# A change to a kernel

A Trainium2 kernel in Tile for eight cores. Each change is traced through the code before it is run; then its result is given, and at the end why.

## The inputs

From the reference program:

~~~python
kernel_name = 'mk_recurrent_d1_jaxref_r8_c84225'
_drawn_inputs = setup_float32
def setup_float32(seed: int=0):
    np.random.seed(seed)
    _w = jnp.asarray
    def _L0_attn_setup():
        import jax, jax.numpy as jnp
        import numpy as np
        H = 16
        EPS = 1e-12
        def _l2norm(t):
            n = jnp.sqrt(jnp.sum(t * t, axis=-1, keepdims=True))
            return t / jnp.maximum(n, EPS)
        key = jax.random.key(0)
        ks = jax.random.split(key, 7)
        B, L, D = (2, 256, 128)
        s = 0.02
        return {'x': jax.random.normal(ks[0], (B, L, D), dtype=jnp.float32), 'Wq': jax.random.normal(ks[1], (D, D), dtype=jnp.float32) * s, 'Wk': jax.random.normal(ks[2], (D, D), dtype=jnp.float32) * s, 'Wv': jax.random.normal(ks[3], (D, D), dtype=jnp.float32) * s, 'Wo': jax.random.normal(ks[4], (D, D), dtype=jnp.float32) * s, 'Wb': jax.random.normal(ks[5], (D, H), dtype=jnp.float32) * s, 'bb': jnp.zeros((H,), dtype=jnp.float32)}
    _L0_attn_in = _L0_attn_setup()
    def _L0_ffn_setup():
        import jax, jax.numpy as jnp
        import numpy as np
        B, S, D, F, E = (8, 128, 128, 512, 8)
        EPS = 1e-05
        key = jax.random.key(0)
        ks = jax.random.split(key, 4)
        s = 0.02
        return {'input_features': jax.random.normal(ks[0], (B, S, D), jnp.float32), 'centroids': jax.random.normal(ks[1], (E, D), jnp.float32) * 0.1, 'ln_g': jnp.ones((E, D), jnp.float32), 'ln_b': jnp.zeros((E, D), jnp.float32), 'w1': jax.random.normal(ks[2], (E, D, F), jnp.float32) * s, 'b1': jnp.zeros((E, F), jnp.float32), 'w2': jax.random.normal(ks[3], (E, F, D), jnp.float32) * s, 'b2': jnp.zeros((E, D), jnp.float32)}
    _L0_ffn_in = _L0_ffn_setup()
    _d = {'L0_attn_x': _L0_attn_in['x'], 'L0_attn_Wq': _L0_attn_in['Wq'], 'L0_attn_Wk': _L0_attn_in['Wk'], 'L0_attn_Wv': _L0_attn_in['Wv'], 'L0_attn_Wo': _L0_attn_in['Wo'], 'L0_attn_Wb': _L0_attn_in['Wb'], 'L0_attn_bb': _L0_attn_in['bb'], 'L0_ffn_centroids': _L0_ffn_in['centroids'], 'L0_ffn_ln_g': _L0_ffn_in['ln_g'], 'L0_ffn_ln_b': _L0_ffn_in['ln_b'], 'L0_ffn_w1': _L0_ffn_in['w1'], 'L0_ffn_b1': _L0_ffn_in['b1'], 'L0_ffn_w2': _L0_ffn_in['w2'], 'L0_ffn_b2': _L0_ffn_in['b2']}
    _x0 = _d['L0_attn_x']
    _d['L0_attn_x'] = jax.random.normal(jax.random.fold_in(jax.random.key(0), 1), (8, 512, 128), dtype=_x0.dtype)
    del _x0
    return _d
def setup_float32(seed=0):
    import zlib
    import numpy as np
    out = dict(_drawn_inputs(seed))
    spreads = {'L0_attn_bb': (0.0, 0.746),
     'L0_ffn_ln_g': (1.0, 0.6),
     'L0_ffn_ln_b': (0.0, 0.8),
     'L0_ffn_b1': (0.0, 0.8),
     'L0_ffn_b2': (0.0, 0.586)}
    factors = {'L0_attn_Wb': 5.661, 'L0_ffn_centroids': 3.4, 'L0_ffn_w1': 6.354, 'L0_ffn_w2': 4.988}
    for name, (base, spread) in spreads.items():
        noise = np.random.default_rng([zlib.crc32(name.encode()), seed]).standard_normal(out[name].shape)
        drawn = base * np.exp(spread * noise) if base else spread * noise
        out[name] = jnp.asarray(drawn.astype(out[name].dtype))
    for name, factor in factors.items():
        out[name] = (out[name] * factor).astype(out[name].dtype)
    return out
def setup_inputs():
    return {k: jnp.asarray(v).astype(jnp.bfloat16) for k, v in setup_float32(0).items()}
~~~

## The kernel

This version passes the check below.

~~~python
import numpy as np
import ml_dtypes
import concourse.bass as bass
from concourse import mybir
from concourse.replica_groups import PhysicalAddress, get_dma_mask_from_physical, logical_to_physical_core_id
F32 = mybir.dt.float32
BF = mybir.dt.bfloat16
FH = mybir.dt.float16
I32 = mybir.dt.int32
I16 = mybir.dt.int16
ALU = mybir.AluOpType
ACT = mybir.ActivationFunctionType
AX = mybir.AxisListType
EPS = 1e-5
NT = 4
NE = 8
CAP = 112
HACT = (0, 3, 4, 7)
WARM = (6, 36)
ORDER = [
    3, 0, 1, 10, 229, 223, 4, 15, 5, 16, 6, 2, 17, 11, 7, 18, 8, 12, 19, 9, 86, 57, 58, 85, 13, 59, 90, 64,
    89, 14, 60, 88, 93, 87, 75, 61, 20, 92, 65, 62, 91, 76, 63, 21, 22, 23, 97, 77, 24, 94, 66, 95, 25, 103,
    26, 70, 96, 27, 67, 28, 104, 107, 29, 68, 30, 102, 108, 113, 31, 69, 32, 33, 105, 106, 34, 35, 71, 83, 98,
    36, 109, 37, 38, 72, 39, 84, 110, 111, 114, 40, 73, 41, 99, 42, 43, 112, 44, 118, 45, 46, 47, 48, 49, 50,
    138, 119, 150, 151, 140, 120, 139, 122, 152, 74, 124, 161, 160, 78, 153, 126, 142, 157, 154, 79, 123, 162,
    125, 158, 159, 147, 127, 121, 148, 51, 52, 53, 54, 149, 55, 56, 100, 141, 173, 101, 115, 116, 155, 129,
    117, 174, 128, 156, 80, 244, 137, 245, 143, 131, 81, 233, 134, 237, 246, 230, 82, 247, 130, 224, 136, 133,
    178, 231, 144, 235, 132, 175, 135, 211, 179, 239, 168, 187, 176, 202, 212, 215, 199, 170, 213, 216, 177,
    203, 180, 225, 248, 188, 226, 200, 240, 227, 166, 241, 232, 189, 228, 236, 242, 164, 243, 181, 145, 190,
    234, 201, 191, 146, 167, 214, 238, 169, 217, 192, 171, 218, 250, 182, 249, 254, 204, 163, 165, 221, 251,
    219, 193, 183, 205, 194, 185, 252, 206, 197, 172, 253, 198, 209, 195, 207, 184, 220, 208, 196, 222, 210,
    186
]
BANKS = [
    0, 1, 3, 2, 4, 5, 7, 6, 1, 1, 7, 6, 5, 3, 0, 3, 4, 2, 1, 6, 0, 2, 3, 4, 4, 1, 5, 3, 5, 7, 7, 2, 0, 6, 2,
    6, 1, 1, 5, 3, 7, 3, 0, 2, 1
]
ASSIGN = {106: 'V', 131: 'V', 132: 'V', 136: 'V', 142: 'V', 143: 'G', 159: 'V', 160: 'G', 161: 'V', 162: 'V', 164: 'G',
          165: 'G', 168: 'G', 169: 'G', 180: 'G', 253: 'V'}
def input_shard_spec():
    return {"L0_attn_x": (("core_a", "core_b", "hbm"), None, None)}
def _consts():
    p = np.arange(128)
    bf = {}
    bf["center"] = np.eye(128) - 1.0 / 128
    bf["triu"] = p[:, None] <= p[None, :]
    bf["row01"] = np.repeat((p[:, None] < 2), 128, axis=1)
    cb = np.zeros((128, 32))
    cb[0] = np.tile(512 * (np.arange(8) - 4), 4)
    cb[1] = -1
    bf["cbase"] = cb
    bf["bones"] = p[:, None] // 8 == p[None, :] // 8
    bf["bones32"] = (p[:, None] // 8) % 4 == np.arange(32)[None, :] // 8
    bf["bones16"] = p[:, None] // 8 == np.arange(16).reshape(4, 4).T.reshape(1, 16)
    bf["causal"] = p[:, None] % 32 <= np.arange(32)[None, :]
    f32 = {}
    f32["eps"] = np.repeat(np.array([[EPS, EPS * EPS]]), 128, axis=0)
    f32["hm4"] = (p[:, None] // 8) % 4 == np.arange(4)[None, :]
    f32["sidx"] = p[:, None] + 512 * (np.arange(8)[None, :] - 4)
    return bf, f32
def _pack(nc, pool):
    bf, f32 = _consts()
    off, cols, o = {}, [], 0
    for d, dt, npdt in ((f32, F32, np.float32), (bf, BF, ml_dtypes.bfloat16)):
        for k, v in d.items():
            raw = np.ascontiguousarray(np.asarray(v, dtype=np.float32).astype(npdt)).view(np.uint16)
            off[k] = (o, raw.shape[1], dt)
            o += raw.shape[1]
            cols.append(raw)
    dram = nc.inline_tensor(np.ascontiguousarray(np.concatenate(cols, axis=1)).view(ml_dtypes.bfloat16), name="consts")
    t = pool.tile([128, o], BF, name="consts_sb")
    return dram, t, {k: (t[:, a:a + n].bitcast(F32) if dt == F32 else t[:, a:a + n]) for k, (a, n, dt) in off.items()}
class _Bank:
    count = 0
    def __init__(self, pool, dt, idx):
        self.pool, self.dt, self.idx, self.t = pool, dt, idx, None
    def __getitem__(self, key):
        if self.t is None:
            b = BANKS[self.idx]
            self.t = self.pool.tile([128, 512 if self.dt == F32 else 1024], self.dt, tag=f"b{b}", name=f"p{self.idx}", bufs=1)
        return self.t[key]
def kernel(tc, ins, outs):
    nc = tc.nc
    out = outs[0]
    V, S, G, T = nc.vector, nc.scalar, nc.gpsimd, nc.tensor
    x_d = ins["L0_attn_x"]
    ops, ALTS = [], {}
    pid = nc.sync.partition_id()
    nbank = [0]
    with tc.sbuf_pool(name="sb", bufs=1) as sb, tc.psum_pool(name="ps", bufs=1) as pp:
        def op(fn):
            ops.append(fn)
        def opx(**alts):
            alts = {k: v if isinstance(v, tuple) else (0.0, v) for k, v in alts.items()}
            ALTS[len(ops)] = {k: v[0] for k, v in alts.items()}
            ops.append(alts[ASSIGN.get(len(ops), next(iter(alts)))][1])
        def bank(dt=F32):
            nbank[0] += 1
            return _Bank(pp, dt, nbank[0] - 1)
        def tile(shape, dt, name):
            return sb.tile(shape, dt, name=name)
        def r4(ap):
            return ap.rearrange("p (i d) -> p i d", i=NT)
        op(lambda: S.preload_act_table_set("natural_log_exp_and_others"))
        ones = tile([128, 128], BF, "ones")
        op(lambda: V.memset(ones[:], 1.0))
        ident = tile([128, 128], BF, "ident")
        op(lambda: G.affine_select(out=ident[:], in_=ones[:], compare_op=ALU.is_equal, fill=0.0, base=0, pattern=[[-1, 128]], channel_multiplier=1))
        xt = tile([128, NT, 128], BF, "xt")
        op(lambda: nc.sync.dma_start(out=xt[:], in_=x_d[0, :, :].rearrange("(p i) d -> p i d", i=NT)))
        cent = tile([8, 128], BF, "cent")
        op(lambda: nc.scalar.dma_start(out=cent[:], in_=ins["L0_ffn_centroids"][:, :]))
        cdram, ctile, C = _pack(nc, sb)
        op(lambda: nc.sync.dma_start(out=ctile[:], in_=cdram[:, :]))
        W = {}
        for k, eng in (("Wq", nc.scalar), ("Wk", nc.sync), ("Wv", nc.scalar)):
            W[k] = tile([128, 128], BF, k)
            op(lambda k=k, eng=eng: eng.dma_start(out=W[k][:], in_=ins["L0_attn_" + k][:, :]))
        wb = tile([128, 16], BF, "wb")
        op(lambda: nc.sync.dma_start(out=wb[:], in_=ins["L0_attn_Wb"][:, :]))
        gb = tile([16, 128], BF, "gb")
        b1b = tile([128, 512], BF, "b1b")
        bb = tile([128, 16], BF, "bb")
        b2b = tile([128, NE, 128], BF, "b2b")
        op(lambda: V.memset(bb[:], 0.0))
        op(lambda: G.dma_start(out=gb[0:8, :], in_=ins["L0_ffn_ln_g"][:, :]))
        op(lambda: G.dma_start(out=gb[8:16, :], in_=ins["L0_ffn_ln_b"][:, :]))
        op(lambda: nc.scalar.dma_start(out=b1b[0:8, :], in_=ins["L0_ffn_b1"][:, :]))
        op(lambda: nc.sync.dma_start(out=bb[0:1, :], in_=ins["L0_attn_bb"][:].unsqueeze(0)))
        w1 = [tile([128, 4, 512], BF, f"w1_{i}") for i in range(2)]
        w2 = [tile([128, 4, 4, 128], BF, f"w2_{i}") for i in range(2)]
        srow = tile([128, 512], FH, "srow")
        sloth = tile([128, NT], FH, "sloth")
        sdram = nc.dram_tensor("slots", [512], FH, kind="Internal")
        pd = bank()
        for n, m in ((4, WARM[0]), (1, WARM[1])):
            for _ in range(m):
                op(lambda n=n: T.matmul(pd[:, 0:128 * n], ones[:], ones[:].unsqueeze(1).broadcast_to([128, n, 128]), start=True, stop=True))
        every = tile([128, 8, 512], BF, "every")
        rank = tile([128, NT, 8], I32, "rank")
        op(lambda: G.iota(rank[:], pattern=[[0, NT], [-1, 8]], base=7, channel_multiplier=0))
        iota = tile([128, 8, CAP], I16, "iota")
        op(lambda: G.iota(iota[:], pattern=[[512, 8], [1, CAP]], base=-2048, channel_multiplier=0))
        pc = bank(BF)
        op(lambda: T.transpose(pc[:, 0:8], cent[:], ident[0:8, 0:8]))
        cTb = tile([128, 8], BF, "cTb")
        op(lambda: V.tensor_copy(cTb[:], pc[:, 0:8]))
        pcc = bank()
        op(lambda: T.matmul(pcc[:, 0:8], C["center"], cTb[:], start=True, stop=True))
        cT = tile([128, 16], BF, "cT")
        op(lambda: V.tensor_copy(cT[:, 0:8], pcc[:, 0:8]))
        op(lambda: V.tensor_tensor(cT[:, 8:16], pcc[:, 0:8], cT[:, 0:8], op=ALU.subtract))
        pxt = bank(BF)
        op(lambda: [T.transpose(pxt[:, i * 128:(i + 1) * 128], xt[:, i, :], ident[:]) for i in range(NT)])
        xT = tile([128, 512], BF, "xT")
        opx(S=(.478, lambda: S.copy(xT[:], pxt[:, 0:512])), V=(.33, lambda: V.tensor_copy(xT[:], pxt[:, 0:512])))
        pa = bank()
        def f_aff():
            r = []
            for i in range(NT):
                r.append(T.matmul(pa[:, i * 8:i * 8 + 8], xT[:, i * 128:(i + 1) * 128], cT[:, 0:8], start=True, stop=False))
                r.append(T.matmul(pa[:, i * 8:i * 8 + 8], xT[:, i * 128:(i + 1) * 128], cT[:, 8:16], start=False, stop=True))
            return r
        op(f_aff)
        key = tile([128, NT, 8], F32, "key")
        op(lambda: V.scalar_tensor_tensor(key[:].bitcast(I32), pa[:, 0:32].bitcast(I32).rearrange("p (i e) -> p i e", e=8), -8, rank[:],
                                          op0=ALU.bitwise_and, op1=ALU.bitwise_or))
        amax = tile([128, NT], F32, "amax")
        op(lambda: V.reduce_max(amax[:], key[:], axis=AX.X))
        oh = tile([128, NT, 8], BF, "oh")
        op(lambda: V.tensor_tensor(oh[:], key[:], amax[:].unsqueeze(2).broadcast_to([128, NT, 8]), op=ALU.is_equal))
        ohf = oh[:].rearrange("p i e -> p (i e)")
        pcum = bank()
        op(lambda: T.matmul(pcum[:, 0:32], C["row01"], C["cbase"], start=True, stop=True, skip_group_check=True))
        def f_cum():
            r = [T.matmul(pcum[:, 0:32], C["triu"], ohf, start=False, stop=True, skip_group_check=True)]
            for k in range(1, NT):
                r.append(T.matmul(pcum[:, 8 * k:32], ones[:], ohf[:, 0:32 - 8 * k], start=False, stop=True, skip_group_check=True))
            return r
        op(f_cum)
        tmp = tile([128, NT, 8], F32, "tmp")
        op(lambda: V.tensor_tensor(tmp[:], pcum[:, 0:32].rearrange("p (i e) -> p i e", e=8), oh[:], op=ALU.mult))
        slot = tile([128, NT], F32, "slot")
        op(lambda: V.reduce_sum(slot[:], tmp[:], axis=AX.X))
        op(lambda: V.tensor_copy(sloth[:], slot[:]))
        for i in range(2):
            op(lambda i=i: nc.sync.dma_start(out=w1[i][:], in_=ins["L0_ffn_w1"][4 * i:4 * i + 4].rearrange("e d f -> d e f")))
            if i == 0:
                op(lambda: nc.sync.dma_start(out=w2[0][:], in_=ins["L0_ffn_w2"][0:4].rearrange("e (p c) d -> p e c d", c=4)))
        op(lambda: nc.sync.dma_start(out=sdram[:].rearrange("(p i) -> p i", i=NT), in_=sloth[:]))
        op(lambda: nc.sync.dma_start(out=w2[1][:], in_=ins["L0_ffn_w2"][4:8].rearrange("e (p c) d -> p e c d", c=4)))
        op(lambda: nc.sync.dma_start(out=srow[:], in_=sdram[:].unsqueeze(0).broadcast_to([128, 512])))
        op(lambda: nc.sync.dma_start(out=b2b[:].rearrange("p e d -> p (e d)"), in_=ins["L0_ffn_b2"][:, :].flatten().unsqueeze(0).broadcast_to([128, 1024])))
        W["Wo"] = tile([128, 128], BF, "Wo")
        op(lambda: nc.sync.dma_start(out=W["Wo"][:], in_=ins["L0_attn_Wo"][:, :]))
        pcnt = bank()
        op(lambda: [T.matmul(pcnt[:, 0:8], ones[:], oh[:, i, :], start=(i == 0), stop=(i == NT - 1)) for i in range(NT)])
        cnt = tile([128, 1], I32, "cnt")
        op(lambda: V.reduce_max(cnt[:], pcnt[:, 0:8], axis=AX.X))
        st = tile([128, NT, 6], F32, "st")
        mv = tile([128, NT, 2], F32, "mv")
        for i in range(NT):
            op(lambda i=i: V.bn_stats(st[:, i, :], xt[:, i, :]))
        for i in range(NT):
            op(lambda i=i: V.bn_aggr(mv[:, i, :], st[:, i, :]))
        ln0, ln1, rr = tile([128, NT], F32, "ln0"), tile([128, NT], F32, "ln1"), tile([128, NT], F32, "rr")
        for s in (slice(0, 2), slice(2, 4)):
            op(lambda s=s: S.activation(ln0[:, s], mv[:, s, 1], ACT.Ln, bias=C["eps"][:, 0:1]))
            op(lambda s=s: S.activation(rr[:, s], ln0[:, s], ACT.Exp, scale=-0.5))
        op(lambda: S.activation(ln1[:], mv[:, :, 1], ACT.Ln, bias=C["eps"][:, 1:2], scale=1.0 + EPS))
        alpha = tile([128, NT], F32, "alpha")
        ia = tile([128, NT], F32, "ia")
        op(lambda: V.tensor_tensor(alpha[:], amax[:], rr[:], op=ALU.mult))
        op(lambda: S.activation(ia[:], alpha[:], ACT.Exp, scale=-1.0))
        op(lambda: V.tensor_scalar(ia[:], ia[:], 1.0, 1e30, op0=ALU.add, op1=ALU.min))
        op(lambda: V.reciprocal(alpha[:], ia[:]))
        xn = tile([128, NT, 128], BF, "xn")
        nmr = tile([128, NT], F32, "nmr")
        op(lambda: V.scalar_tensor_tensor(nmr[:, 2:4], mv[:, 2:4, 0], -1.0, rr[:, 2:4], op0=ALU.mult, op1=ALU.mult))
        for i in range(NT):
            on_v = (.223, lambda i=i: V.tensor_scalar(xn[:, i, :], xt[:, i, :], mv[:, i, 0:1], rr[:, i:i + 1], op0=ALU.subtract, op1=ALU.mult))
            if i < 2:
                opx(V=on_v)
            else:
                opx(S=(.33, lambda i=i: S.activation(xn[:, i, :], xt[:, i, :], ACT.Identity, bias=nmr[:, i:i + 1], scale=rr[:, i:i + 1])), V=on_v)
        xnT = tile([128, 512], BF, "xnT")
        for i in range(0, NT, 2):
            pxn = bank(BF)
            for q in range(2):
                op(lambda i=i, q=q, pxn=pxn: T.transpose(pxn[:, q * 128:(q + 1) * 128], xn[:, i + q, :], ident[:]))
            def f_xnT(f, i=i, pxn=pxn):
                return f(xnT[:].rearrange("p (t i) -> p i t", i=NT)[:, i:i + 2, :], pxn[:, 0:256].rearrange("p (i t) -> p i t", i=2))
            opx(S=(.264, lambda f=f_xnT: f(S.copy)), V=(.33, lambda f=f_xnT: f(V.tensor_copy)))
        ratio = tile([128, NT], F32, "ratio")
        op(lambda: V.tensor_tensor(ratio[:], ln1[:], ln0[:], op=ALU.subtract))
        op(lambda: S.activation(ratio[:], ratio[:], ACT.Exp, scale=-0.5))
        xna = tile([128, NT, 128], BF, "xna")
        op(lambda: G.tensor_tensor(xna[:], xn[:], ia[:].unsqueeze(2).broadcast_to([128, NT, 128]), op=ALU.mult))
        pg = bank(BF)
        op(lambda: T.transpose(pg[:, 0:16], gb[:, :], ident[0:16, 0:16]))
        gbT = tile([128, 16], F32, "gbT")
        op(lambda: V.tensor_copy(gbT[:], pg[:, 0:16]))
        P = tile([128, NT, NE * CAP], BF, "P")
        for i in range(NT):
            op(lambda i=i: V.tensor_scalar(P[:, i, :], iota[:].rearrange("p e s -> p (e s)"), slot[:, i:i + 1], ratio[:, i:i + 1], op0=ALU.is_equal, op1=ALU.mult))
        xg = tile([128, NE, CAP], BF, "xg")
        pgx = [bank(), bank()]
        for i in range(NT):
            for q in range(2):
                op(lambda i=i, q=q: T.matmul(pgx[q][:, 0:4 * CAP], xn[:, i, :], P[:, i, q * 4 * CAP:(q + 1) * 4 * CAP], start=(i == 0), stop=(i == NT - 1)))
        for e in range(NE):
            def f_xg(on_act, e=e, px=pgx[e // 4]):
                src = px[:, (e % 4) * CAP:(e % 4 + 1) * CAP]
                if on_act:
                    return S.activation(xg[:, e, :], src, ACT.Identity, bias=gbT[:, 8 + e:9 + e], scale=gbT[:, e:e + 1])
                return V.tensor_scalar(xg[:, e, :], src, gbT[:, e:e + 1], gbT[:, 8 + e:9 + e], op0=ALU.mult, op1=ALU.add)
            opx(S=(.33, lambda f=f_xg: f(True)), V=(.305, lambda f=f_xg: f(False)))
        fq, fk = bank(), bank()
        qn, kn = tile([128, 512], BF, "qn"), tile([128, 512], BF, "kn")
        sqq, sqk = tile([128, 512], BF, "sqq"), tile([128, 512], BF, "sqk")
        op(lambda: T.matmul(fk[:], W["Wk"][:], xnT[:], start=True, stop=True))
        op(lambda: T.matmul(fq[:], W["Wq"][:], xnT[:], start=True, stop=True))
        opx(S=(.478, lambda: S.copy(kn[:], fk[:])), V=(.6, lambda: V.tensor_copy(kn[:], fk[:])))
        opx(S=(.478, lambda: S.copy(qn[:], fq[:])), V=(.6, lambda: V.tensor_copy(qn[:], fq[:])))
        opx(S=(.478, lambda: S.activation(sqk[:], kn[:], ACT.Square)), V=(.335, lambda: V.tensor_tensor(sqk[:], kn[:], kn[:], op=ALU.mult)),
            G=(1.1, lambda: G.tensor_tensor(sqk[:], kn[:], kn[:], op=ALU.mult)))
        opx(S=(.478, lambda: S.activation(sqq[:], qn[:], ACT.Square)), V=(.335, lambda: V.tensor_tensor(sqq[:], qn[:], qn[:], op=ALU.mult)),
            G=(1.1, lambda: G.tensor_tensor(sqq[:], qn[:], qn[:], op=ALU.mult)))
        pq2, pk2 = bank(), bank()
        rq = tile([128, 512], F32, "rq")
        op(lambda: T.matmul(pq2[:], C["bones"], sqq[:], start=True, stop=True))
        op(lambda: S.activation(rq[:], pq2[:], ACT.Ln))
        op(lambda: S.activation(rq[:], rq[:], ACT.Exp, scale=-0.5))
        op(lambda: [T.matmul(pk2[:, i * 16:(i + 1) * 16], sqk[:, i * 128:(i + 1) * 128], C["bones16"], start=True, stop=True) for i in range(NT)])
        rk = tile([128, 64], F32, "rk")
        op(lambda: S.activation(rk[:], pk2[:, 0:64], ACT.Ln))
        op(lambda: S.activation(rk[:], rk[:], ACT.Exp, scale=-0.5))
        pv, pb = bank(), bank()
        def f_beta():
            r = []
            for i in range(NT):
                r.append(T.matmul(pb[:, i * 16:(i + 1) * 16], xnT[:, i * 128:(i + 1) * 128], wb[:].rearrange("p (g j) -> p j g", j=4), start=True, stop=False))
                r.append(T.matmul(pb[:, i * 16:(i + 1) * 16], C["row01"], bb[:].rearrange("p (g j) -> p j g", j=4), start=False, stop=True))
            return r
        op(f_beta)
        op(lambda: [T.matmul(pv[:, i * 128:(i + 1) * 128], xnT[:, i * 128:(i + 1) * 128], W["Wv"][:].rearrange("p (g j d) -> p j d g", j=4, d=8), start=True, stop=True) for i in range(NT)])
        bs = tile([128, 64], F32, "bs")
        op(lambda: S.activation(bs[:], pb[:, 0:64], ACT.Exp, scale=-1.0))
        op(lambda: S.activation(bs[:], bs[:], ACT.Ln, bias=1.0))
        op(lambda: S.activation(bs[:], bs[:], ACT.Exp, scale=-1.0))
        op(lambda: V.scalar_tensor_tensor(bs[:], rk[:], 1e12, bs[:], op0=ALU.min, op1=ALU.mult))
        vt = tile([128, NT, 32, 4], BF, "vt")
        op(lambda: V.tensor_tensor(vt[:].rearrange("p i (j d) g -> p (i j) d g", d=8), pv[:].rearrange("p (a d g) -> p a d g", d=8, g=4),
                                   bs[:].rearrange("p (a g) -> p a g", g=4).unsqueeze(2).broadcast_to([128, 16, 8, 4]), op=ALU.mult))
        ptk = bank(BF)
        op(lambda: [T.transpose(ptk[:, i * 128:(i + 1) * 128], kn[:, i * 128:(i + 1) * 128], ident[:]) for i in range(NT)])
        kt = tile([128, NT, 128], BF, "kt")
        opx(S=(.478, lambda: S.copy(kt[:].rearrange("p i d -> p (i d)"), ptk[:, 0:512])), V=(.33, lambda: V.tensor_copy(kt[:].rearrange("p i d -> p (i d)"), ptk[:, 0:512])))
        kx = tile([128, 16, 4, 32], BF, "kx")
        for j in range(4):
            kxj = {k: (d, lambda j=j, eng=eng: eng.tensor_scalar(kx[:, :, j, :], kn[:].rearrange("p (c t) -> p c t", t=32), C["hm4"][:, j:j + 1], None, op0=ALU.mult))
                   for k, d, eng in (("V", .263, V), ("G", 1.55, G))}
            opx(S=(.5, lambda j=j: S.mul(kx[:, :, j, :], kn[:].rearrange("p (c t) -> p c t", t=32), C["hm4"][:, j:j + 1])), **kxj)
        PT = tile([128, NE, 512], BF, "PT")
        for e in range(NE):
            opx(**{k: (d, lambda e=e, eng=eng: eng.tensor_scalar(PT[0:CAP, e, :], srow[0:CAP, :], C["sidx"][0:CAP, e:e + 1], None, op0=ALU.is_equal))
                   for k, d, eng in (("V", .263, V), ("G", 1.534, G))})
        pf = [bank(), bank()]
        for q in range(2):
            op(lambda q=q: T.matmul(pf[q][:, 0:256], ident[:], xna[:, 2 * q:2 * q + 2, :].rearrange("p i d -> p (i d)"), start=True, stop=True, skip_group_check=True))
        def f_pf(ee, i):
            return T.matmul(pf[i // 2][:, (i % 2) * 128:(i % 2) * 128 + 128], PT[0:CAP, ee, :].rearrange("s (t i) -> s i t", i=NT)[:, i, :], o[0:CAP, ee, :], start=False, stop=True, skip_group_check=True)
        h = tile([128, NE, 4 * CAP], BF, "h")
        o = tile([128, NE, 128], BF, "o")
        po2 = None
        def f_w1(ph, e):
            r = []
            for c in range(4):
                cs = slice(c * CAP, (c + 1) * CAP)
                r.append(T.matmul(ph[:, cs], w1[e // 4][:, e % 4, :].rearrange("d (f c) -> d c f", c=4)[:, c, :], xg[:, e, :], start=True, stop=True))
            return r
        pb1 = bank(BF)
        op(lambda: [T.transpose(pb1[:, c * 8:c * 8 + 8], b1b[:].rearrange("e (f c) -> e c f", c=4)[0:8, c, :], ident[0:8, 0:8]) for c in range(4)])
        b1T = tile([128, 4, 8], F32, "b1T")
        op(lambda: V.tensor_copy(b1T[:].rearrange("p c e -> p (c e)"), pb1[:, 0:32]))
        def f_h(e, ph):
            return [S.activation(h[:, e, c * CAP:(c + 1) * CAP], ph[:, c * CAP:(c + 1) * CAP], ACT.Relu, bias=b1T[:, c, e:e + 1]) for c in range(4)]
        for e in range(NE):
            ph = bank()
            op(lambda e=e, ph=ph: f_w1(ph, e))
            if e in HACT:
                op(lambda e=e, ph=ph: f_h(e, ph))
            else:
                op(lambda e=e, ph=ph: V.tensor_tensor(h[:, e, :].rearrange("p (c s) -> p c s", c=4), ph[:, 0:4 * CAP].rearrange("p (c s) -> p c s", c=4),
                                                      b1T[:, :, e:e + 1].broadcast_to([128, 4, CAP]), op=ALU.add))
                opx(**{k: (d, lambda e=e, eng=eng: eng.tensor_scalar(h[:, e, :], h[:, e, :], 0.0, None, op0=ALU.max)) for k, d, eng in (("V", .18, V), ("G", 1.35, G))})
            if e % 2 == 0:
                po2 = bank()
            oo = (e % 2) * 128
            op(lambda e=e, po2=po2, oo=oo: [T.matmul(po2[0:CAP, oo:oo + 128], h[:, e, c * CAP:(c + 1) * CAP], w2[e // 4][:, e % 4, c, :],
                                                     start=(c == 0), stop=(c == 3)) for c in range(4)])
            if e % 2 == 1:
                def f_o(e=e, po2=po2):
                    ov = o[0:CAP, e - 1:e + 1, :].rearrange("p e d -> p (e d)")
                    return V.tensor_tensor(ov, po2[0:CAP, 0:256], b2b[0:CAP, e - 1:e + 1, :].rearrange("p e d -> p (e d)"), op=ALU.add)
                op(f_o)
                for ee in (e - 1, e):
                    for q in range(2):
                        op(lambda ee=ee, q=q: [f_pf(ee, i) for i in (2 * q, 2 * q + 1)])
        vdram = nc.dram_tensor("values", [512, 128], BF, kind="Internal")
        vx = tile([128, 16, 32, 4], BF, "vx")
        op(lambda: V.memset(vx[:], 0.0))
        op(lambda: nc.sync.dma_start(out=vdram[:, :].rearrange("(i p) f -> p i f", i=NT), in_=vt[:].rearrange("p i a g -> p i (a g)")))
        for j in range(4):
            op(lambda j=j: nc.sync.dma_start(out=vx[32 * j:32 * j + 32, :, 8 * j:8 * j + 8, :].rearrange("t c a g -> t c (a g)"), in_=vdram[:, 32 * j:32 * j + 32].rearrange("(c t) f -> t c f", t=32)))
        sf = tile([128, 8, 32], BF, "sf")
        zero = tile([128, 128], BF, "zero")
        op(lambda: V.memset(zero[:], 0.0))
        bk = bank()
        def f_st():
            r = [T.matmul(bk[:, 0:32], zero[:], zero[:, 0:32], start=True, stop=True, skip_group_check=True)]
            todo = [(128, s, i) for s in range(2, 8) for i in range(s // 2)] + [(64, s, s // 2) for s in range(1, 8, 2)]
            for n, s, i in todo:
                for g in range(4):
                    gs_ = slice(32 * g, 32 * g + 32)
                    r.append(T.matmul(bk[gs_, s * 32:(s + 1) * 32], kt[0:n, i, gs_], vt[0:n, i, :, g], start=False, stop=True,
                                      tile_position=(0, 32 * g), skip_group_check=True))
            return r
        op(f_st)
        op(lambda: V.tensor_tensor(sf[:, 1:8, :], bk[:, 32:256].rearrange("p (s d) -> p s d", d=32), C["bones32"].unsqueeze(1).broadcast_to([128, 7, 32]), op=ALU.mult))
        sm = tile([128, 4, 16, 32], BF, "sm")
        so = tile([128, 4, 8, 32], BF, "so")
        for g in range(4):
            psc, pso = bank(), bank()
            rows = slice(32 * g, 32 * g + 32)
            op(lambda g=g, rows=rows, psc=psc: [T.matmul(psc[:, c * 32:(c + 1) * 32], kx[rows, c, :, :], qn[rows, c * 32:(c + 1) * 32],
                                                         start=True, stop=True, tile_position=(32 * g, 0)) for c in range(16)])
            op(lambda g=g, rows=rows, pso=pso: [T.matmul(pso[:, b * 32:(b + 1) * 32], kx[rows, 2 * b, :, :], qn[rows, b * 64 + 32:b * 64 + 64],
                                                         start=True, stop=True, tile_position=(32 * g, 0)) for b in range(8)])
            op(lambda g=g, psc=psc: V.tensor_tensor(sm[:, g, :, :], psc[:].rearrange("p (c l) -> p c l", c=16),
                                                    C["causal"].unsqueeze(1).broadcast_to([128, 16, 32]), op=ALU.mult))
            opx(S=(.264, lambda g=g, pso=pso: S.copy(so[:, g, :, :].rearrange("p b l -> p (b l)"), pso[:, 0:256])),
                V=(.335, lambda g=g, pso=pso: V.tensor_copy(so[:, g, :, :].rearrange("p b l -> p (b l)"), pso[:, 0:256])))
        po = bank()
        def f_po():
            r = [T.matmul(po[:, 0:64], zero[:], zero[:, 0:64], start=True, stop=True, skip_group_check=True)]
            for s in range(1, 8):
                for g in range(4):
                    gs_ = slice(32 * g, 32 * g + 32)
                    r.append(T.matmul(po[gs_, s * 64:(s + 1) * 64], sf[gs_, s, :], qn[gs_, s * 64:(s + 1) * 64], start=False, stop=True,
                                      tile_position=(32 * g, 32 * g), skip_group_check=True))
            return r
        op(f_po)
        def f_av():
            r = []
            for c in range(16):
                for g in range(4):
                    r.append(T.matmul(po[32 * g:32 * g + 32, c * 32:(c + 1) * 32], vx[:, c, :, g], sm[:, g, c, :],
                                      start=False, stop=True, tile_position=(0, 32 * g), skip_group_check=True))
            return r
        op(f_av)
        def f_av2():
            r = []
            for b in range(8):
                for g in range(4):
                    r.append(T.matmul(po[32 * g:32 * g + 32, b * 64 + 32:b * 64 + 64], vx[:, 2 * b, :, g], so[:, g, b, :],
                                      start=False, stop=True, tile_position=(0, 32 * g), skip_group_check=True))
            return r
        op(f_av2)
        oT = tile([128, 512], BF, "oT")
        op(lambda: V.scalar_tensor_tensor(oT[:], rq[:], 1e12, po[:], op0=ALU.min, op1=ALU.mult))
        pS = bank()
        op(lambda: [T.matmul(pS[:, i * 128:(i + 1) * 128], oT[:].rearrange("p (t i) -> p i t", i=NT)[:, i, :], W["Wo"][:], start=True, stop=True) for i in range(NT)])
        sv = tile([128, 512], BF, "sv")
        opx(S=(.478, lambda: S.copy(sv[:], pS[:])), V=(.6, lambda: V.tensor_copy(sv[:], pS[:])))
        op(lambda: S.preload_act_table_set("silu_and_others"))
        with tc.manual_schedule():
            for k in (ORDER or range(len(ops))):
                ops[k]()
        gs = tile([128, NT, 128], BF, "gs")
        mine = tile([128, NT, 128], BF, "mine")
        def combine():
            for q in range(2):
                hs = slice(2 * q, 2 * q + 2)
                for i in range(2 * q, 2 * q + 2):
                    S.activation(gs[:, i, :], pf[i // 2][:, (i % 2) * 128:(i % 2) * 128 + 128], ACT.Silu, scale=alpha[:, i:i + 1])
                for i in range(2 * q, 2 * q + 2):
                    V.tensor_tensor(gs[:, i, :], gs[:, i, :], r4(sv[:])[:, i, :], op=ALU.mult)
                V.tensor_tensor(mine[:, hs, :], gs[:, hs, :], xt[:, hs, :], op=ALU.add)
        most = nc.values_load(cnt[0:1, 0:1], min_val=0, max_val=NT * 128)
        free = [f"b{b}" for b in range(8) if b not in [BANKS[p.idx] for p in pf]]
        sk, ik = tile([128, NT], F32, "sk"), tile([128, NE], F32, "ik")
        def spill(n, dt=F32):
            return pp.tile([128, 512 if dt == F32 else 1024], dt, tag=free[n], name=f"spill{n}", bufs=1)
        with tc.If(most > CAP) as overflow:
            for k in range(1, -(-NT * 128 // CAP)):
                G.tensor_scalar(sk[:], slot[:], -float(CAP * k), None, op0=ALU.add)
                G.tensor_scalar(ik[:], C["sidx"], float(CAP * k), None, op0=ALU.add)
                for i in range(NT):
                    G.tensor_scalar(P[:, i, :], iota[:].rearrange("p e s -> p (e s)"), sk[:, i:i + 1], ratio[:, i:i + 1], op0=ALU.is_equal, op1=ALU.mult)
                for e in range(NE):
                    G.tensor_scalar(PT[0:CAP, e, :], srow[0:CAP, :], ik[0:CAP, e:e + 1], None, op0=ALU.is_equal)
                for q in range(2):
                    px = spill(q)
                    for i in range(NT):
                        T.matmul(px[:, 0:4 * CAP], xn[:, i, :], P[:, i, q * 4 * CAP:(q + 1) * 4 * CAP], start=(i == 0), stop=(i == NT - 1))
                    for e in range(4 * q, 4 * q + 4):
                        S.activation(xg[:, e, :], px[:, (e % 4) * CAP:(e % 4 + 1) * CAP], ACT.Identity, bias=gbT[:, 8 + e:9 + e], scale=gbT[:, e:e + 1])
                for e in range(NE):
                    ph, po2 = spill(2 + e % 2), spill(4 + e % 2)
                    f_w1(ph, e)
                    f_h(e, ph)
                    for c in range(4):
                        T.matmul(po2[0:CAP, 0:128], h[:, e, c * CAP:(c + 1) * CAP], w2[e // 4][:, e % 4, c, :], start=(c == 0), stop=(c == 3))
                    S.copy(o[0:CAP, e, :], po2[0:CAP, 0:128])
                    G.tensor_tensor(o[0:CAP, e, :], o[0:CAP, e, :], b2b[0:CAP, e, :], op=ALU.add)
                    for i in range(NT):
                        f_pf(e, i)
            combine()
        with overflow.Else():
            combine()
        with tc.collective(replica_groups=[list(range(8))], shared_outs=[every[:]], sems=2) as cc_:
            for arm in tc.SwitchCoreId([mybir.EngineType.Pool], n=256):
                me = arm.logical % 8
                def phys(r):
                    return logical_to_physical_core_id((arm.logical - me + r) % 128, arm.node_id_4, trn_type="TRN2")
                dst = phys(0)
                if me:
                    pa_ = PhysicalAddress.from_phys(dst)
                    for q in range(2):
                        cc_.remote_dma(every[:, me, q * 256:(q + 1) * 256], mine[:, 2 * q:2 * q + 2, :].rearrange("p i d -> p (i d)"), remote_sem=cc_.sems[q],
                                       pid=pa_.pnc, routing_id=pa_.rid, dma_engine_mask=get_dma_mask_from_physical(phys(me), dst))
                else:
                    n = sum(bin(get_dma_mask_from_physical(phys(r), dst)).count("1") for r in range(1, 8))
                    cc_.wait_entry_barrier(synchronizes=[every[:]])
                    for q in range(2):
                        cc_.wait_inc(cc_.sems[q], n, acquire=[every[:, 1:8, q * 256:(q + 1) * 256]])
        with tc.If(pid == 0):
            for q in range(2):
                nc.sync.dma_start(out=out[0].rearrange("(p i) d -> p i d", i=NT)[:, 2 * q:2 * q + 2, :], in_=mine[:, 2 * q:2 * q + 2, :])
            for q in range(2):
                nc.sync.dma_start(out=out[1:8].rearrange("r (p i) d -> p r (i d)", i=NT)[:, :, q * 256:(q + 1) * 256], in_=every[:, 1:8, q * 256:(q + 1) * 256])
~~~

## The check

Each version is built for the chip and then run in the instruction-level simulator with its race detector on. The run must end, and the outputs must be finite and agree with the reference within bounds. A version can fail by a data race, a semaphore race, a deadlock, NaN or inf, wrong values, a read of memory that it has not written, or a refusal by the build. The simulator fills memory that was never written with NaN and refuses most reads of bytes that still belong to an earlier tile. Tile gives a tile its slot at its first write; tiles of one tag take their slots in the order in which the code first writes them, while other ready work may be reordered; a deadlock over slots is found when the kernel is built.

## Change 1, to the kernel above

~~~diff
--- before.py
+++ after.py
@@ -18,25 +18,25 @@
 HACT = (0, 3, 4, 7)
 WARM = (6, 36)
 ORDER = [
-    3, 0, 1, 10, 229, 223, 4, 15, 5, 16, 6, 2, 17, 11, 7, 18, 8, 12, 19, 9, 86, 57, 58, 85, 13, 59, 90, 64,
-    89, 14, 60, 88, 93, 87, 75, 61, 20, 92, 65, 62, 91, 76, 63, 21, 22, 23, 97, 77, 24, 94, 66, 95, 25, 103,
-    26, 70, 96, 27, 67, 28, 104, 107, 29, 68, 30, 102, 108, 113, 31, 69, 32, 33, 105, 106, 34, 35, 71, 83, 98,
-    36, 109, 37, 38, 72, 39, 84, 110, 111, 114, 40, 73, 41, 99, 42, 43, 112, 44, 118, 45, 46, 47, 48, 49, 50,
-    138, 119, 150, 151, 140, 120, 139, 122, 152, 74, 124, 161, 160, 78, 153, 126, 142, 157, 154, 79, 123, 162,
-    125, 158, 159, 147, 127, 121, 148, 51, 52, 53, 54, 149, 55, 56, 100, 141, 173, 101, 115, 116, 155, 129,
-    117, 174, 128, 156, 80, 244, 137, 245, 143, 131, 81, 233, 134, 237, 246, 230, 82, 247, 130, 224, 136, 133,
-    178, 231, 144, 235, 132, 175, 135, 211, 179, 239, 168, 187, 176, 202, 212, 215, 199, 170, 213, 216, 177,
-    203, 180, 225, 248, 188, 226, 200, 240, 227, 166, 241, 232, 189, 228, 236, 242, 164, 243, 181, 145, 190,
-    234, 201, 191, 146, 167, 214, 238, 169, 217, 192, 171, 218, 250, 182, 249, 254, 204, 163, 165, 221, 251,
-    219, 193, 183, 205, 194, 185, 252, 206, 197, 172, 253, 198, 209, 195, 207, 184, 220, 208, 196, 222, 210,
-    186
+    3, 0, 1, 10, 229, 223, 4, 15, 5, 16, 6, 2, 17, 11, 7, 18, 8, 12, 19, 9, 87, 58, 88, 13, 59, 91, 64, 60,
+    14, 92, 85, 95, 86, 57, 75, 61, 20, 62, 96, 65, 76, 21, 22, 63, 23, 89, 77, 102, 24, 90, 66, 105, 93, 25,
+    26, 106, 67, 27, 28, 29, 68, 30, 94, 97, 31, 69, 32, 70, 33, 104, 34, 35, 36, 37, 103, 38, 39, 40, 110,
+    111, 98, 71, 113, 41, 42, 43, 112, 83, 72, 44, 45, 107, 99, 108, 73, 46, 114, 47, 84, 48, 49, 109, 50, 74,
+    51, 119, 52, 53, 54, 78, 55, 56, 138, 118, 79, 150, 139, 140, 120, 173, 116, 151, 152, 174, 162, 159, 122,
+    142, 124, 161, 157, 147, 153, 121, 123, 148, 125, 154, 160, 127, 149, 141, 117, 126, 100, 155, 101, 128,
+    156, 158, 129, 143, 80, 233, 130, 232, 137, 81, 237, 132, 245, 135, 230, 82, 239, 234, 115, 131, 224, 136,
+    187, 231, 144, 235, 188, 202, 247, 175, 134, 169, 178, 203, 176, 248, 179, 236, 189, 244, 145, 204, 240,
+    238, 180, 241, 133, 225, 199, 243, 211, 226, 242, 215, 200, 227, 190, 212, 191, 228, 163, 177, 216, 246,
+    181, 201, 205, 213, 166, 171, 214, 146, 206, 217, 164, 170, 172, 192, 182, 249, 168, 167, 254, 250, 218,
+    193, 251, 185, 208, 207, 219, 194, 252, 165, 209, 197, 253, 183, 195, 221, 184, 220, 196, 198, 186, 222,
+    210
 ]
 BANKS = [
-    0, 1, 3, 2, 4, 5, 7, 6, 1, 1, 7, 6, 5, 3, 0, 3, 4, 2, 1, 6, 0, 2, 3, 4, 4, 1, 5, 3, 5, 7, 7, 2, 0, 6, 2,
-    6, 1, 1, 5, 3, 7, 3, 0, 2, 1
+    0, 1, 3, 2, 4, 5, 7, 1, 6, 6, 1, 0, 4, 2, 6, 3, 7, 3, 2, 6, 1, 5, 2, 3, 5, 7, 7, 5, 2, 2, 3, 6, 0, 1, 2,
+    3, 5, 7, 6, 3, 5, 0, 4, 4, 2
 ]
-ASSIGN = {106: 'V', 131: 'V', 132: 'V', 136: 'V', 142: 'V', 143: 'G', 159: 'V', 160: 'G', 161: 'V', 162: 'V', 164: 'G',
-          165: 'G', 168: 'G', 169: 'G', 180: 'G', 253: 'V'}
+ASSIGN = {65: 'V', 105: 'V', 135: 'V', 137: 'V', 142: 'V', 143: 'G', 159: 'G', 160: 'V', 161: 'V', 163: 'G', 164: 'G',
+          169: 'G', 180: 'G', 253: 'V'}
 def input_shard_spec():
     return {"L0_attn_x": (("core_a", "core_b", "hbm"), None, None)}
 def _consts():
~~~

### Trace

1. The hunks, in order.
   - ORDER: a new permutation of the op list. It changes the instruction order on TensorE, VectorE, ScalarE and GpSimd, and so the order in which PSUM tiles are first written.
   - BANKS: 45 entries again. It sets the tags b0 to b7 of the lazily made PSUM tiles, and through `free` the spill tags.
   - ASSIGN: engines for 65, 105, 135, 137, 142, 143, 159, 160, 161, 163, 164, 169, 180 and 253. Ops 106, 131, 132, 136, 162, 165 and 168 go back to their first alternative.
   - No shape, SBUF tile, semaphore or formula changes.

2. Numbering the ops by hand:
   - 0-14 set-up, 15-56 warm-up (6+36), 57/58 iotas, 59-63 centroids, 64/65 xT, 66-74 routing, 75-82 DMAs, 83/84 count.
   - 85-92 statistics, 93-102 scalars, 103-106 xn, 107-112 xnT, 113/114 ratio, 115 xna, 116/117 gbT, 118-121 P, 122-129 gather, 130-137 xg.
   - 138-149 q/k, 150-156 beta and v, 157/158 kt, 159-162 kx, 163-170 PT, 171/172 pf start, 173/174 b1T.
   - 175-222 experts, 223 vx memset, 224-228 DMAs, 229 zero, 230/231 state, 232-247 four g groups, 248-254 tail.

   That is 255 ops. All 42 warm-up ops, the late 165, 226 and 210, and the rest each appear once. The old 106, 131, 180 and 253 land on `opx` calls under this count, which confirms it.

3. ASSIGN legality. Does any new 'G' touch PSUM? 143 is `G.tensor_tensor(sqq[:], qn[:], qn[:]...)`, 159 reads kn, 163, 164 and 169 read srow, and 180 reads h, all SBUF. The Trainium skill's PSUM page bars GpSimd from PSUM, and none of these goes there. 65, 135, 137 and 253 on 'V' read one PSUM tensor each. 106, now on ScalarE, reads `nmr[:, i:i + 1]`, so 102 must precede it: the order has 96, ..., 77, 102, ..., 106. 162 goes to `S.mul` on SBUF. Every key is offered by its `opx`.

4. Early data order.
   - 87, 88, 91, 92, 95, 96 complete rows 2-3 of the statistics; 105 then reads `mv` and `rr`. 85, 86, 89, 90, 93, 94 complete rows 0-1 before 104 and 103.
   - 97 follows 90. 98 follows 68, 94 and 96.
   - Routing: 59, 60, 61, 62, 63 and 65 precede 66; then 67 (rank from 57), 68, 69, 70, 71, 72, 73, 74.
   - 78 follows 74, and 80 follows 78. 113 follows 97, and 114 follows 113.
   - 118-121 each follow 73 and 114.
   - 99 reads alpha before 101 overwrites it, and 100 lies between.

   Nothing is read before its producer.

5. Banks, first half. It is enough that every access of a tag's earlier tile is emitted before the later tile's first write.
   - b0: pd (last 56), then pgx1 at 123. 56 is earlier.
   - b1: pc (last 60), pxn0 at 107 (last read 109), pgx0 at 122.
   - b2: pxt (last 65), fk at 138 (read 140), ptk at 157 (read 158), bk at 230.
   - b3: pcc (last 63), pb at 150 (read 152), pk2 at 147 (read 148), psc0 at 232. pb's index 17 is above pk2's 15, yet pb comes first. Does the reversal matter? `if self.t is None:` makes the tile at first use, so the tag sequence is the ORDER sequence, and 152 precedes 147.
   - b4: pa (67), fq at 139 (read 141), pso3 at 245 (read 247), po at 248.
   - b5: pcum (72), pb1 at 173 (read 174), pso0 at 233.
   - b6: pxn1 at 110 (read 112), pg at 116 (read 117), pso1 at 237 (read 239), pq2 at 144.
   - b7: pcnt (read 84), pv at 151 (read 156), ph2 at 187.

6. Banks, second half.
   - b0: the pgx1 reads 134, 135, 136, 137 all precede psc3 at 244; its read 246 precedes po2 of experts 6/7 at 214.
   - b1: the pgx0 reads 130-133 end at 133, ahead of ph7 at 215; its read 216 precedes pf1 at 172.
   - b2: bk's read 231, ph0 at 175, read 176, ph4 at 199, read 200, po2 of 4/5 at 201 and 205, read 206, pS at 252.
   - b3: psc0's read 234, ph5 at 202, read 203, psc2 at 240, read 242, po2 of 0/1 at 177.
   - b5: pso0's read 235, ph1 at 178, read 179, pso2 at 241, read 243, ph3 at 191, read 192.
   - b6: pq2's read 145, ph6 at 211, read 212, pf0 at 171.
   - b7: ph2's read 188, psc1 at 236, read 238, po2 of 2/3 at 190 and 193, read 194.

   No later tile is placed in b1 or b6 after pf. No slot cycle exists.

7. Accumulation groups. Could a start flag erase an open sum?
   - The skill says a `first_mm` matmul clears the bits of the whole bank on its quadrants. pgx0 runs 122, 124, 126, 128 and pgx1 runs 123, 125, 127, 129, in separate banks, each opening with i=0.
   - The po2 pairs (177 then 181, 190/193, 201/205, 214/217) each finish four chunks inside one op before the partner starts, in other columns.
   - pf: 171 and 172 start; the first scatters are 185 on pf0 and 208 on pf1, both later.
   - po: 248 starts, then 249 and 250.
   - pcum: 70 starts, then 71.

   No partial sum is lost.

8. Expert data order. For f_pf, both PT and o are needed.
   - 185 needs 164 and 182; 208 and 207 need 167 and 206; 219 needs 169 and 218; 209 needs 168; 197 needs 166 and 194; 183 needs 163; 195 needs 165; 221 needs 170. All are earlier, and the trailing 184, 220, 196, 198, 186, 222, 210 follow them.
   - xg before f_w1: 132 before 187, 135 before 202, 130 before 175, 131 before 178, 134 before 199, 136 before 211, 137 before 215, 133 before 191.
   - 189, 204, 180 and 213 precede 190, 205, 181 and 214.
   - `o` is defined after `f_pf` in the text, but the lambdas run later.

9. Attention order.
   - All four kx ops, 162, 159, 161, 160, and qn (141) precede 233. 147 follows 142, and 144 follows 143.
   - 155 follows 149 and 154. 230 follows 158, 156 and 229.
   - 249 follows the DMAs 225-228 and 234, 238, 242, 246. 250 follows 235, 239, 243, 247. 251 follows 146 and 250.
   - 252 follows 82, and 253 follows 252.

10. Activation tables. 254 loads silu; does an Exp or Ln follow on ScalarE? The last are 145 and 146, both before 254, and 253 is on VectorE. Apart from the Silu in `combine()`, the overflow arm uses Identity, Relu and copy, the cheap kind the skill lists as filler in every set.

11. Spill tags. pf now sits in b6 and b1, so `free` is b0, b2, b3, b4, b5, b7: six names for `spill(0)` to `spill(5)`. The last holders are read by 218, 253, 182, 251, 192 and 194, all before the branch.

12. Cross-engine cycles. Every producer and every slot release precedes its consumer in one single list, so the waits point backwards only. The collective and the output DMAs are untouched. The riskiest new access is pf1's start at 172 in b1, a bank ph7 held; `op(lambda e=e, ph=ph: f_h(e, ph))` for expert 7 (216), emitted earlier, is its last reader. Forecast: it passes.

Verdict before the run: it passes the check (chance of passing: 96 in 100).

### Result

The version passed the check.

## Why change 1 passed

A near version deadlocked:

~~~text
concourse.bass_interp.DeadlockException: Deadlock detected!
Tile p11_322 (needed by I-323, InstMatmult from kernel.py::233) is waiting for a slot of tag 'b0' of pool 'ps' (bufs=1); all of that tag's slots are held by p10_320.
If the tiles on a line above must be live at the same time, raise bufs= for their tag or give some of them another tag.
Core 0, ins I-324, InstMatmult from kernel.py::233 deadlocked waiting for instruction I-323, InstMatmult from kernel.py::233 to start in instruction I-324
Core 0, ins I-325, InstMatmult from kernel.py::233 deadlocked waiting for instruction I-324, InstMatmult from kernel.py::233 to start in instruction I-325
[cut]
~~~

From that version to this one:

~~~diff
--- before.py
+++ after.py
@@ -15,10 +15,27 @@
 NT = 4
 NE = 8
-CAP = 64
+CAP = 112
 HACT = (0, 3, 4, 7)
 WARM = (6, 36)
-ASSIGN = {}
-ORDER = None
-BANKS = [0] * 400
+ORDER = [
+    3, 0, 1, 10, 229, 223, 4, 15, 5, 16, 6, 2, 17, 11, 7, 18, 8, 12, 19, 9, 87, 58, 88, 13, 59, 91, 64, 60,
+    14, 92, 85, 95, 86, 57, 75, 61, 20, 62, 96, 65, 76, 21, 22, 63, 23, 89, 77, 102, 24, 90, 66, 105, 93, 25,
+    26, 106, 67, 27, 28, 29, 68, 30, 94, 97, 31, 69, 32, 70, 33, 104, 34, 35, 36, 37, 103, 38, 39, 40, 110,
+    111, 98, 71, 113, 41, 42, 43, 112, 83, 72, 44, 45, 107, 99, 108, 73, 46, 114, 47, 84, 48, 49, 109, 50, 74,
+    51, 119, 52, 53, 54, 78, 55, 56, 138, 118, 79, 150, 139, 140, 120, 173, 116, 151, 152, 174, 162, 159, 122,
+    142, 124, 161, 157, 147, 153, 121, 123, 148, 125, 154, 160, 127, 149, 141, 117, 126, 100, 155, 101, 128,
+    156, 158, 129, 143, 80, 233, 130, 232, 137, 81, 237, 132, 245, 135, 230, 82, 239, 234, 115, 131, 224, 136,
+    187, 231, 144, 235, 188, 202, 247, 175, 134, 169, 178, 203, 176, 248, 179, 236, 189, 244, 145, 204, 240,
+    238, 180, 241, 133, 225, 199, 243, 211, 226, 242, 215, 200, 227, 190, 212, 191, 228, 163, 177, 216, 246,
+    181, 201, 205, 213, 166, 171, 214, 146, 206, 217, 164, 170, 172, 192, 182, 249, 168, 167, 254, 250, 218,
+    193, 251, 185, 208, 207, 219, 194, 252, 165, 209, 197, 253, 183, 195, 221, 184, 220, 196, 198, 186, 222,
+    210
+]
+BANKS = [
+    0, 1, 3, 2, 4, 5, 7, 1, 6, 6, 1, 0, 4, 2, 6, 3, 7, 3, 2, 6, 1, 5, 2, 3, 5, 7, 7, 5, 2, 2, 3, 6, 0, 1, 2,
+    3, 5, 7, 6, 3, 5, 0, 4, 4, 2
+]
+ASSIGN = {65: 'V', 105: 'V', 135: 'V', 137: 'V', 142: 'V', 143: 'G', 159: 'G', 160: 'V', 161: 'V', 163: 'G', 164: 'G',
+          169: 'G', 180: 'G', 253: 'V'}
 def input_shard_spec():
     return {"L0_attn_x": (("core_a", "core_b", "hbm"), None, None)}
~~~

The tightest place is the gather pair `pgx = [bank(), bank()]`. Its matmuls alternate in the code, `T.matmul(pgx[q][:, 0:4 * CAP], ...)` with `q` inside `i`, and the new ORDER runs them as 122, 124, 123, 125, 127, 126, 128, 129. In either order both banks hold open sums from 123 to 128, so the two tiles must be live together.

Counting `bank()` calls, they are entries 10 and 11 of BANKS, now 1 and 0: tags b1 and b0. Each is made with `bufs=1`, so each has its own slot.

The near version had `BANKS = [0] * 400`. There p10 and p11 both took tag b0. The message says p11, needed by matmul I-323, waits for b0 while p10_320 holds it, and I-324 waits for I-323 to start. With `ORDER = None` the ops are emitted in the order of the code, so I-324, from the same line, is op 124, p10's next accumulation step. p10 cannot be released until its later matmuls and reads are done, and those sit behind p11's first write.

The rule comes from the message and the code: tiles of one tag that must be live at the same time need separate slots. The message gives the same advice.

Entries 19 and 20, the `pf` pair, are also separated, b6 and b1. Every other reuse of a tag follows the last access of the tile before it in ORDER. CAP and ASSIGN do not explain the message; changing ORDER alone, with one bank, is not run.

On a chip. No chip run of this version is shown, and a pass in the simulator leaves that open.

The trace in hindsight. The forecast was right. Step 5, step 6 and step 7 decided it. Step 5 puts pgx0 in b1 and pgx1 in b0, and step 7 states that their interleaved sums lie "in separate banks", which is exactly what the near version lacked. Step 6 places pf0 in b6 after 212 and pf1 in b1 after 216, with no later tile in either. Recounted: 255 ops, 45 banks, entries 10 and 11 as 1 and 0, entries 19 and 20 as 6 and 1, six free spill tags. The pass settles at the build the doubt about slot cycles and the order of first writes; step 11's overflow arm is not shown to have run.

To carry over. When a change rewrites a bank table or an emission order, list the PSUM tiles whose accumulations interleave and check that each has its own slot (here, its own single-slot tag), then check that every reuse of a slot comes after the earlier tile's last access in that order.
